# A change to a kernel

A Trainium2 kernel in raw Bass. Each change is traced through the code before it is run; then its result is given, and at the end why.

## The inputs

From the reference program:

~~~python
kernel_name = 'mk_decoder_postln_d2_seqx_r8_4d0361'
~~~

The reference program's inputs, by name, type and shape:

~~~text
x: float32 [4, 256, 128]
ctx_1024: float32 [4, 256, 128]
L0_attn_Wq: float32 [128, 1024]
L0_attn_bq: float32 [1024]
L0_attn_Wk: float32 [128, 1024]
L0_attn_bk: float32 [1024]
L0_attn_Wv: float32 [128, 1024]
L0_attn_bv: float32 [1024]
L0_attn_Wo: float32 [1024, 128]
L0_attn_bo: float32 [128]
L0_xattn_Wq: float32 [128, 1024]
L0_xattn_Wkv: float32 [128, 2048]
L0_xattn_Wo: float32 [1024, 128]
L0_xattn_null_kv: float32 [2, 64]
L0_xattn_q_scale: float32 [64]
L0_xattn_k_scale: float32 [64]
L0_xattn_ln_in_g: float32 [128]
L0_xattn_ln_in_b: float32 [128]
L0_xattn_ln_ctx_g: float32 [128]
L0_xattn_ln_ctx_b: float32 [128]
L0_xattn_ln_out_g: float32 [128]
L0_xattn_ln_out_b: float32 [128]
L0_ffn_ln1_g: float32 [128]
L0_ffn_ln1_b: float32 [128]
L0_ffn_ln2_g: float32 [128]
L0_ffn_ln2_b: float32 [128]
L0_ffn_Wq: float32 [128, 128]
L0_ffn_bq: float32 [128]
L0_ffn_Wk: float32 [128, 128]
L0_ffn_bk: float32 [128]
L0_ffn_Wv: float32 [128, 128]
L0_ffn_bv: float32 [128]
L0_ffn_Wp: float32 [128, 128]
L0_ffn_bp: float32 [128]
L0_ffn_gate_W: float32 [128, 8]
L0_ffn_gate_b: float32 [8]
L0_ffn_exp_W1: float32 [8, 128, 512]
L0_ffn_exp_b1: float32 [8, 512]
L0_ffn_exp_W2: float32 [8, 512, 128]
L0_ffn_exp_b2: float32 [8, 128]
L1_attn_Wq: float32 [128, 128]
L1_attn_bq: float32 [128]
L1_attn_Wk: float32 [128, 128]
L1_attn_bk: float32 [128]
L1_attn_Wv: float32 [128, 128]
L1_attn_bv: float32 [128]
L1_ffn_w1_w: float32 [512, 128]
L1_ffn_w1_s: float32 [512]
L1_ffn_w2_w: float32 [512, 128]
L1_ffn_w2_s: float32 [512]
L1_ffn_h1_w: float32 [512, 512]
L1_ffn_h1_s: float32 [512]
L1_ffn_h2_w: float32 [512, 512]
L1_ffn_h2_s: float32 [512]
L1_ffn_w3_w: float32 [128, 512]
L1_ffn_w3_s: float32 [128]
~~~

## The kernel

This version passes the check below. Parts that the changes do not touch are left out, as marked.

~~~python
from contextlib import ExitStack
import concourse.bass as bass
from concourse import mybir
F32 = mybir.dt.float32
BF16 = mybir.dt.bfloat16
I32 = mybir.dt.int32
U32 = mybir.dt.uint32
ALU = mybir.AluOpType
ACT = mybir.ActivationFunctionType
AX = mybir.AxisListType
B, S, D = 4, 256, 128
P = 128
NC = B * S // P
CB = S // P
H, A = 16, 64
# ... lines 16 to 22 stand in the diff
NORM_EPS = 1e-12
MASKED = 1e30
# ... lines 25 to 38 left out
        self.eng, self.sem, self.n = eng, sem, 0
# ... lines 40 to 47 left out
    def step(self, ins):
        self.done(ins)
        self.eng.wait_ge(self.sem, self.n)
def decoder(nc, t):
    ctx = ExitStack()
    with ctx:
        def sb(name, shape, dt=F32):
            return ctx.enter_context(nc.sbuf_tensor(name, shape, dt))
        def sem(name):
            return ctx.enter_context(nc.semaphore(name))
        RING = 4
        ring = ctx.enter_context(nc.psum_tensor("ring", [P, RING, 512], F32))
        ptb = ctx.enter_context(nc.psum_tensor("ptb", [P, CB, 512], F32))
        obank = ctx.enter_context(nc.psum_tensor("obank", [P, 512], F32))
        misc = ctx.enter_context(nc.psum_tensor("misc", [P, 512], F32))
        x_res = sb("x_res", [P, NC, D])
# ... lines 64 to 66 left out
        ident = sb("ident", [P, P])
# ... lines 68 to 74 stand in the diff
        def col(name, i=0, lo=0, hi=P):
            o = COLS[name][0] + i
            return cols[lo:hi, o:o + 1]
# ... lines 78 to 82 left out
        st = sb("st", [P, NC, 6])
# ... lines 84 to 95 stand in the diff
            lo, n = taken[0], 1
            for d in shape[1:]:
                n *= d
            taken[0] += n
            assert taken[0] <= ARENA
            names = "abcd"[:len(shape) - 1]
            return arena[0:shape[0], lo:lo + n].rearrange(f"p ({' '.join(names)}) -> p {' '.join(names)}",
                                                          **dict(zip(names, shape[1:])))
# ... lines 104 to 130 left out
        loadN = sem("loadN")
# ... lines 132 to 188 left out
        misc_done, misc_free = sem("misc_done"), sem("misc_free")
        max_ready, norm_done, ssn_ready = sem("max_ready"), sem("norm_done"), sem("ssn_ready")
        load_first, bo_added = sem("load_first"), sem("bo_added")
        pt_done, pt_free, o_done, o_free = sem("pt_done"), sem("pt_free"), sem("o_done"), sem("o_free")
# ... lines 193 to 211 left out
        G = 4
        NG = H // G
        NGR = B * NG
        CT = 1
# ... lines 216 to 221 left out
        loadE = [sem(f"loadE{e}") for e in range(E)]
        taken[0] = 0
# ... lines 224 to 230 left out
        nmax, nrs = take([P, NGR, 8]), take([P, NGR, 8])
# ... lines 232 to 251 stand in the diff
            s0 = NG * b
            late = int(b < B - 1)
# ... lines 254 to 258 left out
        for b in range(B):
# ... lines 260 to 267 stand in the diff
              "c_var", "c_rstd", "c_xhat", "c_dve_steps", "c_pool_steps"])
        ring_at, misc_at = {}, {}
# ... lines 270 to 276 left out
        for s in range(STEPS):
# ... lines 278 to 286 left out
            if s - C_AT >= FIRST:
# ... lines 288 to 318 stand in the diff
                n = {"proj": HT, "gate1": HB, "fin": 2, "ln_f": 2, "le_f": 2}.get(name, 1)
# ... lines 320 to 322 left out
        fill, n = {}, 0
# ... lines 324 to 327 left out
        def ln_chunks(f):
            kind, hf, i = f
            return range(HT * hf + 2 * i, HT * hf + 2 * i + 2) if kind[2:] == "_f" else range(HT * hf, HT * hf + HT)
# ... lines 331 to 346 stand in the diff
                t_ring_at[kind, u, i] = len(t_ring_at)
        def xbank(f):
            return (obank, misc)[x_at[f] % 2]
        taken[0] = 0
# ... lines 351 to 353 left out
        sc = take([P, NT, CB * H])
# ... lines 355 to 366 stand in the diff
                sp.dma_start(xTa[:, 0:S], t["xT"][0]).then_inc(load_first, 16)
                sp.dma_start(A_wq[:, 0:2 * P], t["A_wq"][:, 0:2 * P]).then_inc(load_first, 16)
                sp.dma_start(A_wv[:, :], t["A_wv"]).then_inc(loadW["A_wv"], 16)
# ... lines 370 to 373 left out
                sp.dma_start(ctx_tok[:, :, :], t["ctx"].rearrange("(j p) d -> p j d", p=P)).then_inc(loadA, 16)
                sp.dma_start(rows[:, :], t["rows"].partition_broadcast(P)).then_inc(loadA, 16)
                sp.dma_start(B_wo[:, :, :], t["B_wo"].rearrange("(a p) d -> p a d", p=P)).then_inc(loadW["B_wo"], 16)
# ... lines 377 to 392 stand in the diff
                        sp.wait_ge(t_hat, hat_at["ln_f", hf, i] + 2)
                        sp.dma_start(t["out"].rearrange("(j p) d -> p j d", p=P)[:, j:j + 2, :], x_res[:, j:j + 2, :]).then_inc(stored, 16)
                sp.wait_ge(stored, 64)
            @block.scalar
            def _(act):
# ... lines 398 to 402 left out
                def narrow_step(s):
# ... lines 404 to 437 left out
                    if CT < s <= NGR + CT:
                        g = s - CT - 1
                        act.wait_ge(c_o_done, g + 1)
                        if g >= 2:
                            act.wait_ge(misc_done, misc_at["tr", g - 2] + 1)
                        nc.scalar.copy(oT4[g % 2][:, :], obank[:, 0:S]).then_inc(c_o_free, 1)
                def tail_step(step):
# ... lines 445 to 451 stand in the diff
                            t0, t1 = [HB * k * (HB * k + 1) // 2 for k in (hf, hf + 1)]
                            nc.scalar.activation(sc[:, t0:t1, :], sc[:, t0:t1, :], ACT.Exp, scale=float(HD) ** -0.5).then_inc(d_exp, 1)
                        elif kind == "gate1":
                            act.wait_ge(x_done, x_at[f] + 1)
                            if hf:
                                act.wait_ge(x_done, x_at["gate2", 0, 0] + 1)
                            nc.scalar.activation(gl[i][:, :, :].rearrange("p c s -> p (c s)"), xbank(f)[:, :], ACT.Gelu_apprx_tanh)\
# ... lines 459 to 471 stand in the diff
                        nc.scalar.activation(f_a[:, u, i, :], ring[:, n % RING, :], ACT.Silu, scale=col("F_s1", i)).then_inc(silu_ready, 1)
                    elif kind in ("hid1", "hid2"):
                        n = t_ring_at[kind, u, i]
                        dst, s = (f_b, "F_h1") if kind == "hid1" else (f_a, "F_h2")
# ... lines 476 to 564 left out
            def _(pe):
# ... lines 566 to 574 left out
                def t_bank(key):
                    n = t_ring_at[key]
# ... lines 577 to 583 stand in the diff
                    if u == 0:
                        pe.wait_ge(c_ring_free, G * (g + 1))
# ... lines 586 to 599 left out
                def narrow_extra(e, s):
                    kind, b = e
                    if misc_at[e]:
# ... lines 603 to 609 stand in the diff
                    for c in range(CB):
# ... lines 611 to 626 left out
                        elif kind == "GATE":
# ... lines 628 to 633 stand in the diff
                        b, q = s // NG, s % NG
# ... lines 635 to 676 left out
                    if 0 <= s < NGR - 1:
                        mask(s + 1, 0)
# ... lines 679 to 684 stand in the diff
                        if f not in x_at:
                            continue
                        if x_at[f] >= 2:
                            pe.wait_ge(x_free, x_at[f] - 1)
                        else:
# ... lines 690 to 705 stand in the diff
                                ins = nc.tensor.transpose(bank[:, j * P:(j + 1) * P], x_res[:, HT * hf + j, :], ident[:, :])
# ... lines 707 to 718 left out
                        elif kind == "gate2":
                            pe.wait_ge(h_ready, HB * (hf + 1))
                            for k in range(HB):
                                for c in range(CB):
                                    for fc in range(CB):
                                        ins = nc.tensor.matmul(bank[:, (CB * k + c) * P:(CB * k + c + 1) * P], gl[k][:, fc, c * P:(c + 1) * P],
                                                               ctx_tok[:, CB * (HB * hf + k) + fc, :], start=fc == 0, stop=fc == CB - 1)
# ... lines 726 to 747 stand in the diff
                        if i == 0:
                            pe.wait_ge(x_free, x_at["T_e", hf, 0] + 1)
                        for w, weights in enumerate((F_w1, F_w2)):
                            nc.tensor.matmul(t_bank(("gated", hf, i, w)), weights[:, i * P:(i + 1) * P], xn_all[:, hf * 512:(hf + 1) * 512],
                                             start=True, stop=True).then_inc(t_ring_done, 1)
                    elif kind in ("hid1", "hid2"):
                        hf = u
                        w, src = (F_h1, f_a) if kind == "hid1" else (F_h2, f_b)
                        bank = t_bank((kind, hf, i))
# ... lines 757 to 762 left out
                    elif kind == "last":
                        hf = u
# ... lines 765 to 771 stand in the diff
                                if tc == 0:
                                    pe.wait_ge(t_ring_free, t_ring_at["hid2", hf, kc] + 1)
# ... lines 774 to 920 left out
            def _(dve):
# ... lines 922 to 929 left out
                def ln_begin(src):
# ... lines 931 to 936 left out
                    ins.then_inc(var_ready, 1)
# ... lines 938 to 964 stand in the diff
                    t_ch.step(ins)
# ... lines 966 to 1006 left out
                def narrow_step(s):
# ... lines 1008 to 1038 left out
                    for e in c_then[s]:
# ... lines 1040 to 1054 left out
                        elif kind == "X2":
                            nc.vector.tensor_scalar(xn_all[:, b * S:(b + 1) * S], misc[:, 0:S], col("C_ln2_g"), col("C_ln2_b"), ALU.mult,
                                                    ALU.add).then_inc(misc_free, 1)
# ... lines 1058 to 1063 stand in the diff
                        xh = x_res[:, HT * hf:HT * hf + HT, :]
                        if f in x_at:
                            if kind == "gate1":
                                dve.wait_ge(gl_ready, HB * hf + i + 1)
                            else:
# ... lines 1069 to 1079 stand in the diff
                                ins = nc.vector.tensor_tensor(qkv[:, j // CB, j % CB, :], bank[:, 0:3 * D], row("D_b"), ALU.add)
                            elif kind == "gate1":
                                g = gl[i][:, :, :].rearrange("p c s -> p (c s)")
                                ins = nc.vector.tensor_tensor(g, g, bank[:, :], ALU.mult)
                            ins.then_inc(x_free, 1)
# ... lines 1085 to 1094 stand in the diff
                            half_end(f)
                        elif kind == "fin":
                            js = slice(HT * hf + 2 * i, HT * hf + 2 * i + 2)
# ... lines 1098 to 1104 left out
                        elif kind == "mix":
# ... lines 1106 to 1119 stand in the diff
                        dve.wait_ge(t_ring_done, n + 1)
# ... lines 1121 to 1298 left out
            def _(pool):
# ... lines 1300 to 1317 left out
                ch.step(nc.gpsimd.affine_select(out=hmask[:, :], in_=hmask[:, :], compare_op=ALU.is_ge, fill=0.0,
                                                base=0, pattern=[[-HD, H]], channel_multiplier=1))
                ch.step(nc.gpsimd.affine_select(out=hmask[:, :], in_=hmask[:, :], compare_op=ALU.is_ge, fill=0.0,
                                                base=HD - 1, pattern=[[HD, H]], channel_multiplier=-1))
# ... lines 1322 to 1325 left out
                for k in (0, 2):
                    nc.gpsimd.affine_select(out=causal[:, k * P:(k + 1) * P], in_=causal[:, k * P:(k + 1) * P], compare_op=ALU.is_ge, fill=MASKED,
                                            base=0, pattern=[[-1, P]], channel_multiplier=1)
# ... lines 1329 to 1335 stand in the diff
                def narrow_step(s):
                    if s == FIRST:
                        c_ch.step(nc.gpsimd.memset(vtn[:, :, :, :, HD:], 0.0))
                        nc.gpsimd.memset(vtn[:, :, :, :, HD], 1.0).then_inc(c_ones, 1)
                    if -1 <= s < NGR - 1 and (s + 1) % NG == 0:
                        b = (s + 1) // NG
                        pool.wait_ge(misc_free, misc_at["QK", b] + 1)
# ... lines 1343 to 1347 left out
                    for kind, b in c_then[s]:
                        if kind == "OUT":
# ... lines 1350 to 1357 stand in the diff
                            t_ch.step(nc.gpsimd.tensor_tensor(veps[:, j:j + n], mv[:, j:j + n, 1], const[:, 1, 0:n], ALU.add))
                            nc.gpsimd.tensor_tensor(rstd[:, j:j + n], veps[:, j:j + n], half[:, 0:n], ALU.pow).then_inc(t_rstd, 1)
# ... lines 1360 to 1408 left out
def layout(i):
# ... lines 1410 to 1419 left out
    for k in ("q", "k", "v"):
# ... lines 1421 to 1429 stand in the diff
        w = i[f"L1_ffn_{k}_w"].T
# ... lines 1431 to 1463 left out
~~~

## The check

Each version is built for the chip and then run in the instruction-level simulator with its race detector on. The run must end, and the outputs must be finite and agree with the reference within bounds. A version can fail by a data race, a semaphore race, a deadlock, NaN or inf, wrong values, a read of memory that it has not written, or a refusal by the build. The simulator fills memory that was never written with NaN and refuses most reads of bytes that still belong to an earlier tile. The race detector takes semaphore waits and drains, with what follows from them, as order. Queue order serves between TensorE's matmuls and transposes, except in the row-tile case below; on another engine it does not order a compute instruction's write after an earlier compute instruction's read, whatever the distance. It also counts as data races, when nothing orders them, two engines on one PSUM bank and 32-partition quadrant, reads included; two matmuls from different row tiles of one tiling mode into one bank and quadrant; and two Pool instructions in which different Q7 cores both read or both write the same 16 partitions, the cores being counted from each operand's start partition. A wait on an engine's compute instruction covers its earlier compute instructions. Most reads of SBUF or PSUM bytes last written under another tensor's name are refused, padding included.

## Change 1, to the kernel above

~~~diff
--- before.py
+++ after.py
@@ -16,7 +16,10 @@
 PAIRS = H // 2
 HD = D // H
 E, FF = 8, 4 * D
-FILL = [1, 1, 1, 1, 2, 3, 2]
+FILL = [0, 0, 0, 2, 2, 2, 2, 2]
+MORE, TILES, REGION = 7, 15, 512
+PACK = 2 * FF + FF // 128 + D
+ND = 6
 ARENA = 40000
 FC = FF // P
 LN_EPS = 1e-5
@@ -68,7 +71,9 @@
         CONSTS = [-0.5, LN_EPS, float(A) ** 0.5, -float(A) ** 0.5]
         const = sb("const", [P, len(CONSTS), 64])
         C_wq, C_wk, C_wv, C_wp = [sb("C_w" + n, [P, D]) for n in "qkvp"]
-        M_gw, M_b2 = sb("M_gw", [P, E]), sb("M_b2", [E, D])
+        M_gw = sb("M_gw", [P, E])
+        tri, ones = sb("tri", [P, P], BF16), sb("ones", [P, P], BF16)
+        picked, zero = sb("picked", [P, NC, E], BF16), sb("zero", [P, D])
         hmask, gmask = sb("hmask", [P, H]), sb("gmask", [P, H // 4])
         causal, identb = sb("causal", [P, P + S], BF16), sb("identb", [P, P], BF16)
         half = const[:, 0, :]
@@ -84,12 +89,16 @@
         mv = sb("mv", [P, NC, 2])
         veps = sb("veps", [P, NC])
         rstd = sb("rstd", [P, NC])
+        xs_dram = [nc.dram_tensor("xs%d" % i, (E * REGION, D), F32, kind="Internal").ap() for i in range(2)]
+        ys_dram = [nc.dram_tensor("ys%d" % i, (E * REGION, D), F32, kind="Internal").ap() for i in range(2)]
         xn_all = sb("xn_all", [P, NC * P])
         hat = sb("hat", [P, NC, D])
         ys = [sb("y%d" % i, [P, CB, D]) for i in range(2)]
         y2, xhat = sb("y2", [P, CB, D]), sb("xhat", [P, CB, D])
         scrap = sb("scrap", [P, 1])
-        topi, iot, iof = sb("topi", [P, NC, E], U32), sb("iot", [P, E], I32), sb("iof", [P, E])
+        topi, iot, iof = sb("topi", [P, NC, E], U32), sb("iot", [P, 2 * E + 3 + 2 * MORE], I32), sb("iof", [P, 2 * E + 3 + 2 * MORE])
+        scan = [sb("scan%d" % i, [P, 4 + E]) for i in range(4)]
+        posi, listed = sb("posi", [P, NC, 2], I32), sb("listed", [P, 2, 2, MORE], I32)
         arena = sb("arena", [P, ARENA])
         taken = [0]
         def take(shape):
@@ -232,20 +241,25 @@
         x1 = take([P, 2, CB, D])
         lmv2, lve2, lrs2 = take([P, B, CB, 2]), take([P, B, CB]), take([P, B, CB])
         ARENA_TOP = taken[0]
-        M_w1, M_w2, M_b1 = take([P, E, FF]), take([P, E, FC, D]), take([P, E, FC])
+        M_st = take([P, E, PACK])
         ctxT, D_w = take([P, B, S]), take([P, 3 * D])
         F_w1, F_w2 = take([P, FF]), take([P, FF])
         F_h1, F_h2, F_w3 = take([P, FC, FF]), take([P, FC, FF]), take([P, FC, D])
-        mid = [take([P, FC, 512]) for i in range(2)]
+        mid = [take([P, FC, P]) for i in range(3)]
+        xst, xdy, xT = take([P, E, D]), [take([P, D]) for i in range(ND)], take([P, 3, P])
+        ysb = take([P, 4, D])
+        chosen, placed = take([P, NC, 2, E]), take([P, CB, 2, E])
+        here, posf, counts, over, big = take([P, CB, E]), take([P, CB, 2]), take([P, E]), take([P, E]), take([P, E, 3])
+        under, weighed = take([P, MORE, E]), take([P, MORE, E])
+        n_under, n_over, first, base = take([P, MORE]), take([P, MORE]), take([P, MORE]), take([P, MORE])
         logits, top = take([P, NC, E]), take([P, NC, E])
         topf = take([P, NC, 2])
         gap, e2, w01 = take([P, NC]), take([P, NC]), take([P, NC, 2])
-        wa, wb, wts = take([P, NC, E]), take([P, NC, E]), take([P, NC, E])
-        wT = take([E, NC * P])
+        wa = take([P, NC, E])
         FIRST = -3
         C_AT = NP + 2
         OVER = C_AT + FIRST
-        CSTEPS = NGR + CT + 6
+        CSTEPS = NGR + CT + 7
         c_extras = {s: [] for s in range(FIRST, CSTEPS)}
         c_dve = {s: [] for s in range(FIRST, CSTEPS)}
         for b in range(B):
@@ -260,8 +274,9 @@
             late = int(b < B - 1)
             c_extras[NG * b + NG + CT + 4 + late].append(("X2", b))
             c_extras[NG * b + NG + CT + 5 + late].append(("GATE", b))
+            c_extras[NG * b + NG + CT + 6 + late].append(("RANK", b))
         c_first = {s: [e for e in c_extras[s] if e[0] in ("QK", "V", "OT")] for s in c_extras}
-        c_then = {s: [e for e in c_extras[s] if e[0] in ("OUT", "X2", "GATE")] for s in c_extras}
+        c_then = {s: [e for e in c_extras[s] if e[0] in ("OUT", "X2", "GATE", "RANK")] for s in c_extras}
         (c_ring_done, c_ring_free, c_max, c_pt_done, c_pt_free, c_pt_act, c_o_done, c_o_free, c_ones, kz_pool,
          c_var, c_rstd, c_xhat, c_dve_steps, c_pool_steps) = map(sem, [
              "c_ring_done", "c_ring_free", "c_max", "c_pt_done", "c_pt_free", "c_pt_act", "c_o_done", "c_o_free", "c_ones", "kz_pool",
@@ -288,31 +303,36 @@
                 count_narrow(s - C_AT)
         for s in range(STEPS - C_AT, CSTEPS):
             count_narrow(s)
-        U = 2 * E
+        U = 2 * TILES
         HT = NC // 2
         HB = B // 2
         steps = []
         for u in range(U):
             steps.append(("mid", u, 0))
-            if u:
-                steps.append(("out", u - 1, 0))
-        steps.append(("out", U - 1, 0))
+            if u >= 2:
+                steps.append(("out", u - 2, 0))
+        steps += [("out", U - 2, 0), ("out", U - 1, 0)]
+        def tile_of(u):
+            hf, i = u // TILES, u % TILES
+            return (hf, i, None) if i < E else (hf, i, MORE * hf + i - E)
+        def expert_w(u):
+            hf, i, n = tile_of(u)
+            w = M_st[:, i, :] if n is None else M_dy[n % ND][:, :]
+            return w[:, 0:FF], w[:, FF:2 * FF].rearrange("p (h d) -> p h d", d=D), w[:, 2 * FF:2 * FF + FC], w[:, 2 * FF + FC:PACK]
+        def unit(n):
+            return TILES * (n // MORE) + E + n % MORE
         for hf in range(2):
             steps += [("gated", hf, i) for i in range(FC)]
             steps += [("hid1", hf, i) for i in range(FC)] + [("hid2", hf, i) for i in range(FC)]
             steps.append(("last", hf, 0))
         before = {e: [] for e in steps + [("end", 0, 0)]}
-        before["out", 0, 0] += [("gate", 0, 0)]
-        before["mid", 6, 0] += [("wT", 0, 0)]
-        before["out", 5, 0] += [("b2", 0, 0), ("gate", 1, 0)]
-        before["mid", 7, 0] += [("wT", 1, 0)]
-        before["out", 6, 0] += [("b2", 1, 0)]
         for hf, at in enumerate([
-                {"ln_c": ("mid", 9, 0), "le_c": ("mid", 9, 0), "T_c": ("mid", 10, 0), "proj": ("out", 9, 0), "score": ("out", 9, 0),
-                 "mix": ("out", 10, 0), "ln_d": ("mid", 12, 0), "le_d": ("mid", 12, 0), "T_d": ("out", 12, 0), "gate1": ("mid", 14, 0),
-                 "gate2": ("out", 13, 0), "ln_e": ("mid", 15, 0), "le_e": ("mid", 15, 0), "T_e": ("out", 15, 0),
-                 "fin": ("gated", 1, 0), "ln_f": ("gated", 1, 2), "le_f": ("gated", 1, 3)},
-                {"ln_c": ("gated", 0, 0), "le_c": ("gated", 0, 2), "T_c": ("gated", 0, 3), "proj": ("hid1", 0, 0), "score": ("hid1", 0, 0),
+                {"gate": ("mid", 4, 0), "gath": ("mid", 17, 0), "comb": ("mid", 22, 0), "ln_c": ("mid", 22, 0), "le_c": ("mid", 23, 0),
+                 "T_c": ("mid", 24, 0), "proj": ("mid", 25, 0), "score": ("mid", 26, 0), "mix": ("mid", 27, 0), "ln_d": ("mid", 28, 0),
+                 "le_d": ("out", 27, 0), "T_d": ("out", 28, 0), "gate1": ("gated", 0, 0), "gate2": ("gated", 0, 0), "ln_e": ("gated", 0, 0),
+                 "le_e": ("gated", 0, 0), "T_e": ("gated", 0, 0), "fin": ("gated", 1, 0), "ln_f": ("gated", 1, 2), "le_f": ("gated", 1, 3)},
+                {"gate": ("mid", 19, 0), "gath": ("gated", 0, 0), "comb": ("gated", 0, 1), "ln_c": ("gated", 0, 1), "le_c": ("gated", 0, 2),
+                 "T_c": ("gated", 0, 3), "proj": ("hid1", 0, 0), "score": ("hid1", 0, 0),
                  "mix": ("hid1", 0, 1), "ln_d": ("hid1", 0, 1), "le_d": ("hid1", 0, 1), "T_d": ("hid2", 0, 1), "gate1": ("hid2", 0, 2),
                  "gate2": ("hid2", 0, 3), "ln_e": ("hid2", 0, 3), "le_e": ("hid2", 0, 3), "T_e": ("last", 0, 0)}]):
             for name, e in at.items():
@@ -331,16 +351,13 @@
         x_at, t_ring_at, ln_at, hat_at = {}, {}, {}, {}
         for e in ORDER:
             for f in before[e]:
-                if f[0] in ("wT", "b2", "T_c", "proj", "T_d", "gate1", "gate2", "T_e"):
+                if f[0] in ("T_c", "proj", "T_d", "gate1", "gate2", "T_e"):
                     x_at[f] = len(x_at)
                 if f[0].startswith("ln_"):
                     ln_at[f] = len(ln_at)
                     hat_at[f] = sum(len(ln_chunks(g)) for g in hat_at)
             kind, u, i = e
-            if kind == "mid":
-                for hc in range(FC):
-                    t_ring_at["mid", u, hc] = len(t_ring_at)
-            elif kind == "gated":
+            if kind == "gated":
                 for w in range(2):
                     t_ring_at["gated", u, i, w] = len(t_ring_at)
             elif kind in ("hid1", "hid2"):
@@ -355,12 +372,19 @@
         smax, ssum = take([P, B, CB * H]), take([P, B, CB * H])
         att = take([P, B, CB * D])
         gl = [take([P, CB, S]) for i in range(HB)]
+        M_dy = [arena[:, taken[0] + k * PACK:taken[0] + (k + 1) * PACK] for k in range(ND)]
         f_a, f_b = take([P, 2, FC, 512]), take([P, 2, FC, 512])
+        gath = take([P, HT, 2, D])
         assert taken[0] <= ARENA_TOP
-        (t_ring_done, t_ring_free, out_done, out_free, x_done, x_free, t_var, t_rstd, t_hat, gap_ready, e2_ready, wts_ready, iot_ready,
+        sel_ready, pos_ready, list_ready = sem("sel_ready"), sem("pos_ready"), sem("list_ready")
+        zero_set, zeroed, tile_done, tile_free = sem("zero_set"), sem("zeroed"), sem("tile_done"), sem("tile_free")
+        mid_done, mid_free, y_ready, combined = sem("mid_done"), sem("mid_free"), sem("y_ready"), sem("combined")
+        scattered, gathered, xs_in = [[sem(n + str(i)) for i in range(2)] for n in ("scattered", "gathered", "xs_in")]
+        loadD, y_out = [sem("loadD%d" % i) for i in range(ND)], [sem("y_out%d" % i) for i in range(4)]
+        (t_ring_done, t_ring_free, out_done, out_free, x_done, x_free, t_var, t_rstd, t_hat, gap_ready, e2_ready, iot_ready,
          last_done, fin_read, d_arg, d_exp, gl_ready, h_ready, silu_ready, t_dve, t_pool, stored) = map(sem, [
              "t_ring_done", "t_ring_free", "out_done", "out_free", "x_done", "x_free", "t_var", "t_rstd", "t_hat", "gap_ready", "e2_ready",
-             "wts_ready", "iot_ready", "last_done", "fin_read", "d_arg", "d_exp", "gl_ready", "h_ready", "silu_ready", "t_dve", "t_pool", "stored"])
+             "iot_ready", "last_done", "fin_read", "d_arg", "d_exp", "gl_ready", "h_ready", "silu_ready", "t_dve", "t_pool", "stored"])
         with nc.Block() as block:
             @block.sync
             def _(sp):
@@ -377,16 +401,50 @@
                 sp.dma_start(B_wq[:, :], t["B_wq"]).then_inc(loadW["B_wq"], 16)
                 sp.dma_start(A_wo[:, :, :], t["A_wo"].rearrange("(a p) d -> p a d", p=P)).then_inc(loadW["A_wo"], 16)
                 sp.dma_start(B_wkv[:, :], t["B_wkv"]).then_inc(loadW["B_wkv"], 16)
-                for dst, src in [(C_wq, "C_wq"), (C_wk, "C_wk"), (C_wv, "C_wv"), (C_wp, "C_wp"), (M_gw, "M_gw"), (M_b2, "M_b2")]:
+                for dst, src in [(C_wq, "C_wq"), (C_wk, "C_wk"), (C_wv, "C_wv"), (C_wp, "C_wp"), (M_gw, "M_gw")]:
                     sp.dma_start(dst[:, :], t[src]).then_inc(loadN, 16)
+                sp.wait_ge(zero_set, 1)
+                for dram in xs_dram + ys_dram:
+                    sp.dma_start(dram.rearrange("(n p) d -> p n d", p=P), zero[:, :].unsqueeze(1).broadcast_to([P, E * REGION // P, D]))\
+                        .then_inc(zeroed, 16)
                 sp.wait_ge(misc_free, misc_at["CX", B - 1, 0] + 1)
                 for e in range(E):
-                    for dst, src in [(M_w1[:, e, :], t["M_w1"][e]), (M_b1[:, e, :], t["M_b1"][e]), (M_w2[:, e, :, :], t["M_w2"][e])]:
-                        sp.dma_start(dst, src).then_inc(loadE[e], 16)
+                    sp.dma_start(M_st[:, e, :], t["M_pack"][e]).then_inc(loadE[e], 16)
                 for dst, src in [(D_w[:, :], t["D_w"]), (ctxT[:, :, :], t["ctxT"].rearrange("b p s -> p b s")),
                                  (F_w1[:, :], t["F_w1"]), (F_w2[:, :], t["F_w2"]), (F_h1[:, :, :], t["F_h1"]),
                                  (F_h2[:, :, :], t["F_h2"]), (F_w3[:, :, :], t["F_w3"])]:
                     sp.dma_start(dst, src).then_inc(loadF, 16)
+                def tokens(hf):
+                    sp.wait_ge(scattered[hf], 16 * 2 * HT)
+                    sp.dma_start(xst[:, :, :], xs_dram[hf].rearrange("(e r) d -> r e d", r=REGION)[0:P]).then_inc(xs_in[hf], 16)
+                def expert(n):
+                    hf, i, k = n // MORE, n % MORE, n % ND
+                    if i == 0:
+                        sp.wait_ge(list_ready, hf + 1)
+                    if n >= ND:
+                        sp.wait_ge(y_ready, unit(n - ND) + 1)
+                    e = sp.value_load(listed[0:1, hf, 0, i:i + 1], min_val=0, max_val=E - 1)
+                    row_ = sp.value_load(listed[0:1, hf, 1, i:i + 1], min_val=0, max_val=E * REGION - P)
+                    sp.dma_start(xdy[k][:, :], xs_dram[hf][bass.ds(row_, P), :]).then_inc(loadD[k], 16)
+                    sp.dma_start(M_dy[k][:, :], t["M_pack"][bass.ds(e, 1)].rearrange("o p f -> (o p) f")).then_inc(loadD[k], 16)
+                    return row_
+                def result(u, row_):
+                    hf, i, n = tile_of(u)
+                    sp.wait_ge(y_ready, u + 1)
+                    to = ys_dram[hf][REGION * i:REGION * i + P, :] if n is None else ys_dram[hf][bass.ds(row_, P), :]
+                    sp.dma_start(to, ysb[:, u % 4, :]).then_inc(y_out[u % 4], 16)
+                where = {}
+                tokens(0)
+                sp.wait_ge(c_o_done, NGR)
+                for n in range(ND):
+                    where[unit(n)] = expert(n)
+                for u in range(U):
+                    result(u, where.get(u))
+                    for n in range(ND, 2 * MORE):
+                        if unit(n - ND) + n // MORE == u:
+                            where[unit(n)] = expert(n)
+                    if u == E:
+                        tokens(1)
                 for hf in range(2):
                     for i in range(2):
                         j = HT * hf + 2 * i
@@ -445,7 +503,7 @@
                     for f in before[step]:
                         kind, hf, i = f
                         if kind == "gate":
-                            act.wait_ge(gap_ready, hf + 1)
+                            act.wait_ge(gap_ready, HB * (hf + 1))
                             nc.scalar.activation(e2[:, HT * hf:HT * hf + HT], gap[:, HT * hf:HT * hf + HT], ACT.Exp).then_inc(e2_ready, 1)
                         elif kind == "mix":
                             act.wait_ge(d_arg, hf + 1)
@@ -459,13 +517,19 @@
                                 .then_inc(gl_ready, 1)
                     kind, u, i = step
                     if kind == "mid":
-                        if u >= 2:
-                            act.wait_ge(out_done, u - 1)
+                        for v in ([0, 1] if u == 0 else [u + 1] if u + 1 < U else []):
+                            act.wait_ge(tile_done, v + 1)
+                            if v >= 3:
+                                act.wait_ge(mid_done, v - 2)
+                            nc.scalar.activation(xT[:, v % 3, :], ring[:, 3, 0:P], ACT.Identity, bias=col("C_ln2_b"), scale=col("C_ln2_g"))\
+                                .then_inc(tile_free, 1)
+                        act.wait_ge(mid_done, u + 1)
+                        if u >= 3:
+                            act.wait_ge(out_done, u - 2)
+                        b1 = expert_w(u)[2]
                         for hc in range(FC):
-                            n = t_ring_at["mid", u, hc]
-                            act.wait_ge(t_ring_done, n + 1)
-                            nc.scalar.activation(mid[u % 2][:, hc, :], ring[:, n % RING, :], ACT.Gelu, bias=M_b1[:, u % E, hc:hc + 1])\
-                                .then_inc(t_ring_free, 1)
+                            ins = nc.scalar.activation(mid[u % 3][:, hc, :], ring[:, u % 3, hc * P:(hc + 1) * P], ACT.Gelu, bias=b1[:, hc:hc + 1])
+                        ins.then_inc(mid_free, 1)
                     elif kind == "gated":
                         n = t_ring_at["gated", u, i, 0]
                         act.wait_ge(t_ring_done, n + 1)
@@ -577,7 +641,8 @@
                     if n >= RING:
                         pe.wait_ge(t_ring_free, n - RING + 1)
                     else:
-                        pe.wait_ge(c_ring_free, G * NGR)
+                        pe.wait_ge(mid_free, U)
+                        pe.wait_ge(tile_free, U)
                     return ring[:, n % RING, :]
                 def narrow_tiles(g, u):
                     n = TU * g + u
@@ -603,7 +668,7 @@
                         pe.wait_ge(misc_free, misc_at[e])
                     xb = xn_all[:, b * S:(b + 1) * S]
                     if s == FIRST:
-                        pe.wait_ge(loadN, 96)
+                        pe.wait_ge(loadN, 80)
                     if kind == "QK":
                         nc.tensor.matmul(misc[:, 0:S], C_wq[:, :], xb, start=True, stop=True)
                         ins = nc.tensor.matmul(misc[:, S:2 * S], C_wk[:, :], xb, start=True, stop=True)
@@ -628,6 +693,21 @@
                             if c == 0:
                                 pe.wait_ge(misc_free, misc_at["X2", b] + 1)
                             ins = nc.tensor.matmul(misc[:, c * E:(c + 1) * E], xc, M_gw[:, :], start=True, stop=True)
+                        elif kind == "RANK":
+                            if c == 0:
+                                pe.wait_ge(sel_ready, b + 1)
+                                nc.tensor.matmul(misc[:, 0:CB * E], tri[:, :], picked[:, CB * b:CB * b + CB, :], start=True, stop=False,
+                                                 skip_group_check=True)
+                                ins = nc.tensor.matmul(misc[:, E:2 * E], ones[:, :], picked[:, CB * b, :], start=False, stop=True,
+                                                       skip_group_check=True)
+                            elif b % 2:
+                                for j in (CB * b - 2, CB * b - 1):
+                                    nc.tensor.matmul(misc[:, 0:CB * E].rearrange("p (c e) -> p c e", c=CB), ones[:, :],
+                                                     picked[:, j, :].unsqueeze(1).broadcast_to([P, CB, E]), start=False, stop=True,
+                                                     skip_group_check=True)
+                                for j in range(4):
+                                    ins = nc.tensor.matmul(misc[:, CB * E:(CB + 1) * E], ones[:, :], picked[:, CB * b - 2 + j, :], start=j == 0,
+                                                           stop=j == 3, skip_group_check=True)
                     ins.then_inc(misc_done, 1)
                 def narrow_step(s):
                     if 0 <= s < NGR:
@@ -679,6 +759,18 @@
                         mask(s + 1, 1)
                     if CT <= s < NGR + CT:
                         narrow_tiles(s - CT, 2)
+                def turn(u):
+                    hf, i, n = tile_of(u)
+                    if u == 0:
+                        pe.wait_ge(c_ring_free, G * NGR)
+                    else:
+                        pe.wait_ge(tile_free, u)
+                    if n is None:
+                        pe.wait_ge(xs_in[hf], 16)
+                    else:
+                        pe.wait_ge(loadD[n % ND], 32 * (n // ND + 1))
+                    x = xst[:, i, :] if n is None else xdy[n % ND][:, :]
+                    nc.tensor.transpose(ring[:, 3, 0:P], x, ident[:, :]).then_inc(tile_done, 1)
                 def tail_step(step):
                     for f in before[step]:
                         kind, hf, i = f
@@ -690,16 +782,7 @@
                             pe.wait_ge(c_o_free, NGR)
                             pe.wait_ge(misc_free, len(misc_at))
                         bank = xbank(f)
-                        if kind == "wT":
-                            pe.wait_ge(wts_ready, hf + 1)
-                            for j in range(HT):
-                                ins = nc.tensor.transpose(bank[0:E, j * P:(j + 1) * P], wts[:, HT * hf + j, :], ident[:, :])
-                        elif kind == "b2":
-                            pe.wait_ge(x_free, x_at["wT", hf, 0] + 1)
-                            for j in range(HT):
-                                ins = nc.tensor.matmul(bank[:, j * P:(j + 1) * P], wT[:, (HT * hf + j) * P:(HT * hf + j + 1) * P], M_b2[:, :],
-                                                       start=True, stop=True)
-                        elif kind in ("T_c", "T_d", "T_e"):
+                        if kind in ("T_c", "T_d", "T_e"):
                             n = hat_at["ln" + kind[1:], hf, 0]
                             for j in range(HT):
                                 pe.wait_ge(t_hat, n + j + 1)
@@ -726,22 +809,29 @@
                         ins.then_inc(x_done, 1)
                     kind, u, i = step
                     if kind == "mid":
-                        e, hf = u % E, u // E
-                        pe.wait_ge(loadE[e], 48)
+                        for v in ([0, 1] if u == 0 else [u + 1] if u + 1 < U else []):
+                            turn(v)
+                        hf, i, n = tile_of(u)
+                        w1 = expert_w(u)[0]
+                        pe.wait_ge(tile_free, u + 1)
+                        if n is None:
+                            pe.wait_ge(loadE[i], 16)
+                        if u >= 3:
+                            pe.wait_ge(mid_free, u - 2)
                         for hc in range(FC):
-                            nc.tensor.matmul(t_bank(("mid", u, hc)), M_w1[:, e, hc * P:(hc + 1) * P], xn_all[:, hf * 512:(hf + 1) * 512],
-                                             start=True, stop=True).then_inc(t_ring_done, 1)
+                            ins = nc.tensor.matmul(ring[:, u % 3, hc * P:(hc + 1) * P], w1[:, hc * P:(hc + 1) * P], xT[:, u % 3, :],
+                                                   start=True, stop=True)
+                        ins.then_inc(mid_done, 1)
                     elif kind == "out":
-                        pe.wait_ge(t_ring_free, t_ring_at["mid", u, FC - 1] + 1)
+                        w2 = expert_w(u)[1]
+                        pe.wait_ge(mid_free, u + 1)
                         if u >= 2:
-                            pe.wait_ge(out_free, u - 1)
+                            pe.wait_ge(y_ready, u - 1)
                         else:
                             pe.wait_ge(c_pt_free, 2 * NGR)
                             pe.wait_ge(c_pt_act, NGR)
-                        for tc in range(HT):
-                            for hc in range(FC):
-                                ins = nc.tensor.matmul(ptb[:, u % 2, tc * P:(tc + 1) * P], mid[u % 2][:, hc, tc * P:(tc + 1) * P],
-                                                       M_w2[:, u % E, hc, :], start=hc == 0, stop=hc == FC - 1)
+                        for hc in range(FC):
+                            ins = nc.tensor.matmul(ptb[:, u % 2, 0:D], mid[u % 3][:, hc, :], w2[:, hc, :], start=hc == 0, stop=hc == FC - 1)
                         ins.then_inc(out_done, 1)
                     elif kind == "gated":
                         hf = u
@@ -765,7 +855,7 @@
                         for tc in range(HT):
                             piece = tc // 2
                             if tc % 2 == 0 and hf == 0:
-                                pe.wait_ge(out_free, U - 1 + piece)
+                                pe.wait_ge(y_ready, U - 1 + piece)
                             elif tc % 2 == 0:
                                 pe.wait_ge(fin_read, piece + 1)
                             for kc in range(FC):
@@ -938,27 +1028,64 @@
                     lns[0] += 1
                 c_ch = Chain(dve, c_dve_steps)
                 t_ch = Chain(dve, t_dve)
-                def gate(hf):
-                    js = slice(HT * hf, HT * hf + HT)
-                    for j in range(HT * hf, HT * hf + HT):
+                def pick(b):
+                    js = slice(CB * b, CB * b + CB)
+                    for j in range(CB * b, CB * b + CB):
                         ins = nc.vector.max(top[:, j, :], logits[:, j, :])
                     t_ch.step(ins)
                     nc.vector.tensor_tensor(gap[:, js], top[:, js, 1], top[:, js, 0], ALU.subtract).then_inc(gap_ready, 1)
-                    for j in range(HT * hf, HT * hf + HT):
+                    for j in range(CB * b, CB * b + CB):
                         ins = nc.vector.max_index(topi[:, j, :], top[:, j, :], logits[:, j, :])
                     t_ch.step(ins)
                     t_ch.step(nc.vector.tensor_copy(topf[:, js, :], topi[:, js, 0:2]))
+                    dve.wait_ge(iot_ready, 2)
+                    t_ch.step(nc.vector.tensor_tensor(chosen[:, js, :, :], iof[:, 0:E].unsqueeze(1).unsqueeze(1).broadcast_to([P, CB, 2, E]),
+                                                      topf[:, js, :].unsqueeze(3).broadcast_to([P, CB, 2, E]), ALU.is_equal))
+                    nc.vector.tensor_tensor(picked[:, js, :], chosen[:, js, 0, :], chosen[:, js, 1, :], ALU.add).then_inc(sel_ready, 1)
+                def place(b, free):
+                    js = slice(CB * b, CB * b + CB)
+                    ins = nc.vector.tensor_tensor(here[:, :, :], misc[:, 0:CB * E].rearrange("p (c e) -> p c e", c=CB),
+                                                  iof[:, E:2 * E].unsqueeze(1).broadcast_to([P, CB, E]), ALU.add)
+                    if b % 2:
+                        ins = nc.vector.tensor_copy(counts[:, :], misc[:, CB * E:(CB + 1) * E])
+                    ins.then_inc(misc_free, 1)
+                    dve.wait_ge(misc_free, free)
+                    t_ch.step(nc.vector.tensor_tensor(placed[:, :, :, :], here[:, :, :].unsqueeze(2).broadcast_to([P, CB, 2, E]),
+                                                      chosen[:, js, :, :], ALU.mult))
+                    t_ch.step(nc.vector.tensor_reduce(posf[:, :, :], placed[:, :, :, :], AX.X, ALU.add))
+                    nc.vector.tensor_copy(posi[:, js, :], posf[:, :, :]).then_inc(pos_ready, 1)
+                def tile_list(hf):
+                    o = 2 * E
+                    t_ch.step(nc.vector.tensor_tensor(big[:, :, :], counts[:, :].unsqueeze(2).broadcast_to([P, E, 3]),
+                                                      iof[:, o:o + 3].unsqueeze(1).broadcast_to([P, E, 3]), ALU.is_gt))
+                    nc.vector.tensor_reduce(over[:, :], big[:, :, :], AX.X, ALU.add)
+                    t_ch.step(nc.vector.tensor_reduce(scan[0][:, 4:], big[:, :, :], AX.X, ALU.add))
+                    for k in range(3):
+                        t_ch.step(nc.vector.tensor_tensor(scan[k + 1][:, 4:], scan[k][:, 4:], scan[k][:, 4 - 2 ** k:4 + E - 2 ** k], ALU.add))
+                    number, row0 = iof[:, o + 3:o + 3 + MORE], iof[:, o + 3 + MORE:o + 3 + 2 * MORE]
+                    t_ch.step(nc.vector.tensor_tensor(under[:, :, :], scan[3][:, 4:].unsqueeze(1).broadcast_to([P, MORE, E]),
+                                                      number.unsqueeze(2).broadcast_to([P, MORE, E]), ALU.is_le))
+                    t_ch.step(nc.vector.tensor_tensor(weighed[:, :, :], under[:, :, :], over[:, :].unsqueeze(1).broadcast_to([P, MORE, E]), ALU.mult))
+                    nc.vector.tensor_reduce(n_under[:, :], under[:, :, :], AX.X, ALU.add)
+                    t_ch.step(nc.vector.tensor_reduce(n_over[:, :], weighed[:, :, :], AX.X, ALU.add))
+                    t_ch.step(nc.vector.scalar_tensor_tensor(first[:, :], n_under[:, :], float(REGION), row0, ALU.mult, ALU.add))
+                    t_ch.step(nc.vector.scalar_tensor_tensor(base[:, :], n_over[:, :], -float(P), first[:, :], ALU.mult, ALU.add))
+                    nc.vector.tensor_scalar(listed[:, hf, 0, :], n_under[:, :], float(E - 1), None, ALU.min)
+                    nc.vector.tensor_scalar(listed[:, hf, 1, :], base[:, :], float(E * REGION - P), None, ALU.min).then_inc(list_ready, 1)
+                def gate(hf):
+                    js = slice(HT * hf, HT * hf + HT)
                     dve.wait_ge(e2_ready, hf + 1)
                     t_ch.step(nc.vector.tensor_scalar(wa[:, js, 0], e2[:, js], 1.0, None, ALU.add))
                     t_ch.step(nc.vector.reciprocal(w01[:, js, 0], wa[:, js, 0]))
                     t_ch.step(nc.vector.tensor_tensor(w01[:, js, 1], w01[:, js, 0], e2[:, js], ALU.mult))
-                    dve.wait_ge(iot_ready, 2)
-                    for k, dst in enumerate([wa, wb]):
-                        t_ch.step(nc.vector.tensor_tensor(dst[:, js, :], iof[:, :].unsqueeze(1).broadcast_to([P, HT, E]),
-                                                        topf[:, js, k:k + 1].broadcast_to([P, HT, E]), ALU.is_equal))
-                        t_ch.step(nc.vector.tensor_tensor(dst[:, js, :], dst[:, js, :], w01[:, js, k:k + 1].broadcast_to([P, HT, E]), ALU.mult))
-                    nc.vector.tensor_tensor(wts[:, js, :], wa[:, js, :], wb[:, js, :], ALU.add).then_inc(wts_ready, 1)
-                    dve.wait_ge(wts_ready, hf + 1)
+                def combine(hf):
+                    dve.wait_ge(gathered[hf], 16 * 2 * HT)
+                    for k in range(2):
+                        for j in range(HT):
+                            x = x_res[:, HT * hf + j, :]
+                            ins = nc.vector.scalar_tensor_tensor(x, gath[:, j, k, :], w01[:, HT * hf + j, k:k + 1], x, ALU.mult, ALU.add)
+                        t_ch.step(ins)
+                    dve.sem_inc(combined, 1)
                 def half_begin(f):
                     for j in ln_chunks(f):
                         ins = nc.vector.bn_stats(st[:, j, :], x_res[:, j, :])
@@ -1058,6 +1185,12 @@
                         elif kind == "GATE":
                             nc.vector.tensor_tensor(logits[:, CB * b:CB * b + CB, :], misc[:, 0:CB * E].rearrange("p (c e) -> p c e", c=CB),
                                                     rowb("M_gb", CB), ALU.add).then_inc(misc_free, 1)
+                            dve.wait_ge(misc_free, misc_at[e] + 1)
+                            pick(b)
+                        elif kind == "RANK":
+                            place(b, misc_at[e] + 1)
+                            if b % 2:
+                                tile_list(b // 2)
                 def tail_step(step):
                     for f in before[step]:
                         kind, hf, i = f
@@ -1069,11 +1202,9 @@
                                 dve.wait_ge(x_done, x_at[f] + 1)
                             bank = xbank(f)
                             tok = bank[:, :].rearrange("p (j d) -> p j d", d=D)
-                            if kind == "wT":
-                                ins = nc.vector.tensor_copy(wT[:, hf * 512:(hf + 1) * 512], bank[0:E, :])
-                            elif kind in ("T_c", "T_d", "T_e"):
+                            if kind in ("T_c", "T_d", "T_e"):
                                 ins = nc.vector.tensor_copy(xn_all[:, hf * 512:(hf + 1) * 512], bank[:, :])
-                            elif kind in ("b2", "gate2"):
+                            elif kind == "gate2":
                                 ins = nc.vector.tensor_tensor(xh, tok, xh, ALU.add)
                             elif kind == "proj":
                                 j = HT * hf + i
@@ -1085,10 +1216,12 @@
                             if kind == "gate1":
                                 dve.wait_ge(x_free, x_at[f] + 1)
                                 dve.sem_inc(h_ready, 1)
-                            if kind in ("gate2", "b2", "proj"):
+                            if kind in ("gate2", "proj"):
                                 dve.wait_ge(x_free, x_at[f] + 1)
                         elif kind == "gate":
                             gate(hf)
+                        elif kind == "comb":
+                            combine(hf)
                         elif f in ln_at:
                             half_begin(f)
                         elif kind.startswith("le_"):
@@ -1106,14 +1239,10 @@
                             mix(hf)
                     kind, u, i = step
                     if kind == "out":
-                        hf = u // E
                         dve.wait_ge(out_done, u + 1)
-                        for tc in range(HT):
-                            j = HT * hf + tc
-                            ins = nc.vector.scalar_tensor_tensor(x_res[:, j, :], ptb[:, u % 2, tc * P:(tc + 1) * P],
-                                                                 wts[:, j, u % E:u % E + 1], x_res[:, j, :], ALU.mult, ALU.add)
-                        ins.then_inc(out_free, 1)
-                        dve.wait_ge(out_free, u + 1)
+                        if u >= 4:
+                            dve.wait_ge(y_out[u % 4], 16 * (u // 4))
+                        nc.vector.tensor_tensor(ysb[:, u % 4, :], ptb[:, u % 2, 0:D], expert_w(u)[3], ALU.add).then_inc(y_ready, 1)
                     elif kind == "gated":
                         n = t_ring_at["gated", u, i, 1]
                         dve.wait_ge(silu_ready, FC * u + i + 1)
@@ -1329,7 +1458,17 @@
                 nc.gpsimd.tensor_copy(identb[:, :], ident[:, :])
                 lns = 0
                 c_ch = Chain(pool, c_pool_steps)
-                nc.gpsimd.iota(iot[:, :], [[1, E]], 0, 0).then_inc(iot_ready, 1)
+                for k in range(4):
+                    nc.gpsimd.memset(scan[k][:, 0:4], 0.0)
+                nc.gpsimd.memset(zero[:, :], 0.0).then_inc(zero_set, 1)
+                ch.step(nc.gpsimd.memset(ones[:, :], 1.0))
+                nc.gpsimd.affine_select(out=tri[:, :], in_=ones[:, :], compare_op=ALU.is_ge, fill=0.0, base=-1, pattern=[[1, P]], channel_multiplier=-1)
+                o = 2 * E
+                nc.gpsimd.iota(iot[:, 0:E], [[1, E]], 0, 0)
+                nc.gpsimd.iota(iot[:, E:o], [[REGION, E]], 0, 0)
+                nc.gpsimd.iota(iot[:, o:o + 3], [[P, 3]], P, 0)
+                nc.gpsimd.iota(iot[:, o + 3:o + 3 + MORE], [[1, MORE]], 0, 0)
+                nc.gpsimd.iota(iot[:, o + 3 + MORE:], [[P, MORE]], P, 0).then_inc(iot_ready, 1)
                 pool.wait_ge(iot_ready, 1)
                 nc.gpsimd.tensor_copy(iof[:, :], iot[:, :]).then_inc(iot_ready, 1)
                 t_ch = Chain(pool, t_pool)
@@ -1350,8 +1489,27 @@
                             pool.wait_ge(c_var, b + 1)
                             c_ch.step(nc.gpsimd.tensor_tensor(lve2[:, b, :], lmv2[:, b, :, 1], const[:, 1, 0:CB], ALU.add))
                             nc.gpsimd.tensor_tensor(lrs2[:, b, :], lve2[:, b, :], half[:, 0:CB], ALU.pow).then_inc(c_rstd, 1)
+                    for kind, b in c_then[s]:
+                        if kind == "RANK":
+                            pool.wait_ge(pos_ready, b + 1)
+                            if b == 0:
+                                pool.wait_ge(zeroed, 64)
+                            for j in range(CB * b, CB * b + CB):
+                                for k in range(2):
+                                    nc.gpsimd.indirect_dma_start(xs_dram[b // HB], bass.IndirectOffsetOnAxis(posi[:, j, k:k + 1], 0), hat[:, j, :], None)\
+                                        .then_inc(scattered[b // HB], 16)
                 def tail_step(step):
                     for f in before[step]:
+                        if f[0] == "gath":
+                            hf = f[1]
+                            for k in range(4):
+                                pool.wait_ge(y_out[k], 16 * len(range(k, TILES * (hf + 1), 4)))
+                            if hf:
+                                pool.wait_ge(combined, 1)
+                            for j in range(HT):
+                                for k in range(2):
+                                    nc.gpsimd.indirect_dma_start(gath[:, j, k, :], None, ys_dram[hf],
+                                                                 bass.IndirectOffsetOnAxis(posi[:, HT * hf + j, k:k + 1], 0)).then_inc(gathered[hf], 16)
                         if f in ln_at:
                             j, n = ln_chunks(f)[0], len(ln_chunks(f))
                             pool.wait_ge(t_var, ln_at[f] + 1)
@@ -1421,9 +1579,10 @@
         a["C_w" + k] = i["L0_ffn_W" + k]
     a["C_wp"] = i["L0_ffn_Wp"]
     a["M_gw"] = i["L0_ffn_gate_W"]
-    a["M_w1"], a["M_b2"] = i["L0_ffn_exp_W1"], i["L0_ffn_exp_b2"]
-    a["M_b1"] = i["L0_ffn_exp_b1"].reshape(E, FC, P).transpose(0, 2, 1)
-    a["M_w2"] = i["L0_ffn_exp_W2"].reshape(E, FC, P, D).transpose(0, 2, 1, 3)
+    w2 = i["L0_ffn_exp_W2"].reshape(E, FC, P, D).transpose(0, 2, 1, 3).reshape(E, P, FF)
+    b1 = i["L0_ffn_exp_b1"].reshape(E, FC, P).transpose(0, 2, 1)
+    b2 = np.broadcast_to(i["L0_ffn_exp_b2"][:, None, :], (E, P, D))
+    a["M_pack"] = np.concatenate([i["L0_ffn_exp_W1"], w2, b1, b2], axis=2)
     a["D_w"] = np.concatenate([i[f"L1_attn_W{k}"].T for k in "qkv"], axis=1)
     a["F_w1"], a["F_w2"] = i["L1_ffn_w1_w"].T, i["L1_ffn_w2_w"].T
     for k in ("h1", "h2", "w3"):
~~~

### Trace

1. Hunks in order.
- Constants: MORE=7, TILES=15, REGION=512, PACK=1156, ND=6. SBUF `tri`, `ones`, `picked`, `zero`, `scan`, `posi`, `listed`; wider `iot`/`iof`; DRAM `xs_dram`, `ys_dram`.
- Arena: `M_st`, three `mid`, `xst`, `xdy`, `xT`, `ysb` and routing buffers; `M_dy` aliases `f_a`/`f_b`; `gath` follows.
- Schedule: RANK extras, U=30 units, out lags mid by 2, and new places for the tail extras.
- SP: zeroing, packed expert loads, `tokens`, `expert`, `result`.
- ACT: `xT` affine, Gelu per tile. PE: RANK, `turn`, mid in ring banks 0-2, transposes in bank 3, out in `ptb`.
- DVE: `pick`, `place`, `tile_list`, `gate`, `combine`, `ysb`. Pool: constants, scatters, gathers. Host: `M_pack`.

2. Constants. `affine_select` with base -1 and x-p keeps x>p, so `tri` gives an exclusive prefix over tokens. The iota spans are 0:8, 8:16, 16:19, 19:26 and 26:33, and the width is 16+3+14=33. DVE waits `iot_ready` 2, which covers the earlier Pool writes of `tri` and `scan`; PE follows through `sel_ready`.

3. RANK in PSUM. The first matmul has start=True and sets bits on columns 0:16; the `ones` product adds on 8:16. For odd b two broadcasts add the previous batch's chunks to both halves. Only then does `start=j == 0` on columns 16:24 clear bank bits; data in 0:16 stays and nothing adds there afterwards. The stationary and moving operands are both bf16 and small integers are exact.

4. `place`. `here` adds 512e, the product with `chosen` and the reduction give a unique row per token and k. Can `posf` be rewritten while the copy to `posi` reads it? The next batch's `placed` goes through `t_ch.step`, whose wait covers that copy. No hazard there.

5. `tile_list`. Thresholds 128, 256, 384 give extra tiles per expert; shifts 1, 2, 4 form an inclusive sum over 8. For 1024 choices at least 129, 257 or 385 are needed for 1, 2 or 3 extras, so at most 7 fit and MORE suffices. `base` = 512e + 128(i+1) - 128*n_over, correct for a used entry. For an unused entry i >= total: n_under=8, base = 4096+128(i+1-total) >= 4224, clamped to 3968, with expert clamped to 7. Every unused entry of a half therefore has row 3968.

6. Tokens. Each half has 8 scatters; `scattered` reaches 128 = 16*2*HT. SP waits for that before `xst`. For half 1 the first `expert(7)` comes at u = unit(1)+1 = 10, after `tokens(1)` at u=8. `result(8)` has waited `y_ready` 9, so units 0-7 no longer read `xst`. `zeroed` 64 precedes the first scatter and, by transitivity, all `ys` stores.

7. Expert slots. `expert(n)` for n>=6 waits `y_ready` unit(n-6)+1, which follows that unit's PE, ACT and DVE reads. `turn` waits `loadD` 32*(n//6+1). n=13 is issued after result(24) and needed at unit 29. Is `f_a` written while `M_dy[0]` bias (offset 1028) is read by out 28? PE's gated matmul waits `x_free` for T_e, a DVE instruction behind out 29; ACT waits on that matmul. Ordered. `gath` lies past 8192 > 6936 words.

8. Units. PE turns 0 and 1, ACT makes `xT` 0 and 1, PE mid 0 needs `tile_free` 1. `xT` slot 0 at v=3 waits `mid_done` 1; `mid` slot 0 at u=3 waits `out_done` 1; ring bank 0 at u=3 waits `mid_free` 1. At u=17, out 15 waits `y_ready` 14. Last: mid 29, out 27, out 28, out 29, with `if u + 1 < U` ending the turns. "last" waits `y_ready` 29 and 30 for the two `ptb` banks. No cycle appears.

9. Results. `ysb` slot u%4 waits `y_out[u%4]` at 16*(u//4). Pool's gather for half 0 waits 64, 64, 64, 48, matching units 0..14. `combine` waits 128, and half 1 gathers after `combined` 1.

10. Do two stores hit the same DRAM rows? `result` writes `ys_dram[hf][bass.ds(row_, P), :]` for every extra unit, unused ones included. With 1024 choices over 8 experts the mean is 128, so about half the experts exceed one tile; three to five extras are plausible and two or more entries stay unused. For total=4, units 12, 13 and 14 all store rows 3968..4095 of `ys_dram[0]`.

11. What orders unit 13's store behind unit 12's? SP waits only `y_ready` 14. DVE out 13 waits `y_out[1]` at 48, i.e. unit 9. Unit 12 posts on `y_out[0]`, waited on by DVE only at unit 16. Both are SP DMAs, and the Trainium skill's DMA page states that two DMAs through the same engine are not ordered; only the completion semaphore orders them. The overlap is unordered write against write. The bytes are equal for both (same zero or same expert-7 rows), so values would not suffer. A real expert-7 fourth tile would collide likewise.

12. Remaining points. The writer of `hat` in the narrow phase, whether late narrow buffers lie under `M_dy`, and the `misc_at` count are left out and not judged. The space total cannot be formed; the additions outside the arena are about 1.7 KiB a partition.

13. Weighing. The routing arithmetic, slot waits and aliasing close. The duplicate stores at row 3968 have no closing line and occur whenever a half has two unused extras, which ordinary routing gives. The forecast is a DRAM data race; the doubt is whether the detector follows register-addressed DRAM stores; if it does not, identical bytes would let it pass.

Verdict before the run: it fails with a data race (chance of passing: 42 in 100).

### Result

The version passed the check.

## Why change 1 passed

A near version failed with a data race:

~~~text
RaceCondition: Single-core race (core 0)
WRITE(arena) without proper synchronization with prior op WRITE(arena) which is Activation instruction #578, but this WRITE is only synchronized with Activation instructions through #569.
Prior Instruction I-1523 : ACT TensorCopy out=[dt.float32@arena_set+36672:[[40000, 128], [1, 256]]] in=[dt.float32@obank_set:[[512, 128], [1, 256]]]  update:S[o_free]++1
Current Instruction I-8817 :  PL Memset out=[dt.float32@arena_set+36892:[[40000, 128], [1, 4]]] mode=Const constant=0 
~~~

From that version to this one (the hunks that bear on the fault; 2 others are left out):

~~~diff
--- before.py
+++ after.py
@@ -98,4 +98,5 @@
         scrap = sb("scrap", [P, 1])
         topi, iot, iof = sb("topi", [P, NC, E], U32), sb("iot", [P, 2 * E + 3 + 2 * MORE], I32), sb("iof", [P, 2 * E + 3 + 2 * MORE])
+        scan = [sb("scan%d" % i, [P, 4 + E]) for i in range(4)]
         posi, listed = sb("posi", [P, NC, 2], I32), sb("listed", [P, 2, 2, MORE], I32)
         arena = sb("arena", [P, ARENA])
@@ -250,5 +251,4 @@
         chosen, placed = take([P, NC, 2, E]), take([P, CB, 2, E])
         here, posf, counts, over, big = take([P, CB, E]), take([P, CB, 2]), take([P, E]), take([P, E]), take([P, E, 3])
-        scan = [take([P, 4 + E]) for i in range(4)]
         under, weighed = take([P, MORE, E]), take([P, MORE, E])
         n_under, n_over, first, base = take([P, MORE]), take([P, MORE]), take([P, MORE]), take([P, MORE])
@@ -1459,4 +1459,6 @@
                 lns = 0
                 c_ch = Chain(pool, c_pool_steps)
+                for k in range(4):
+                    nc.gpsimd.memset(scan[k][:, 0:4], 0.0)
                 nc.gpsimd.memset(zero[:, :], 0.0).then_inc(zero_set, 1)
                 ch.step(nc.gpsimd.memset(ones[:, :], 1.0))
@@ -1473,6 +1475,4 @@
                 def narrow_step(s):
                     if s == FIRST:
-                        for k in range(4):
-                            nc.gpsimd.memset(scan[k][:, 0:4], 0.0)
                         c_ch.step(nc.gpsimd.memset(vtn[:, :, :, :, HD:], 0.0))
                         nc.gpsimd.memset(vtn[:, :, :, :, HD], 1.0).then_inc(c_ones, 1)
~~~

The easiest place to break was the zeroed padding of `scan`, which Pool writes very early. In this version `scan` comes from `sb("scan%d" % i, [P, 4 + E])`, so `memset(scan[k][:, 0:4], 0.0)` in the prologue touches bytes that no other name uses.

The near version took `scan` from the arena and cleared it at `s == FIRST`, while an earlier phase still used that space. Its message shows the clear of 4 elements at 36892 falling inside the 256 elements from 36672 that ACT I-1523 copies out of `obank`. Pool was synchronized only through ACT #569, and the copy is #578. The rule, from the message and the check, is that a write must be ordered after another engine's earlier write of the same bytes by semaphore waits or drains, with what follows from them.

The DRAM side holds through `zeroed` 64. All four fills precede the first scatter, then `scattered`, `xs_in` and `y_ready` precede the `ys_dram` stores.

Extra tiles with no work can share row 3968. Their stores carry equal bytes, so their order cannot change the result. Whether the run had two such tiles, or how the detector treats register-addressed stores, is not shown.

On a chip. No chip run of this version is shown, and a pass in the simulator leaves that open.

The trace in hindsight. Steps 10, 11 and 13 led to the wrong forecast. The overlap from `ys_dram[hf][bass.ds(row_, P), :]` and the lack of a completion wait are read correctly, and the Trainium skill's DMA page says that a later write there may finish before an earlier one. What was assumed is that the inputs leave two unused entries in a half and that the detector reports such a pair. Neither is printed, and the pass does not say which failed. Step 11 had already shown equal bytes, so no value fault could follow. The passing version still has this pattern, without harm by value.

Step 2 covered `scan` only as a wait for its reader. No step asked what its early clear might overwrite; `scan = [sb(...)]` outside `arena` answers that. Step 6 is right about `zeroed`. The recounted slots, loads and `y_out` values in steps 7 to 9 stand.

To carry over. When a new buffer is cleared before an earlier phase ends, check whether its bytes are its own or carved from an arena that phase still writes. For register-addressed stores that may coincide, separate the missing order from whether the bytes differ and whether the inputs make them meet.
